# A change to a kernel

A Trainium2 kernel in raw Bass. Each change is traced through the code before it is run; then its result is given, and at the end why.

## The inputs

The reference program's inputs, by name, type and shape:

~~~text
x: float32 [8, 256, 512]
ctx_2048: float32 [8, 256, 512]
mask_Bx1x2048_bf1: bool [8, 1, 512]
mask_1x1xSxS2_fc1: float32 [1, 1, 256, 256]
mask_Bx1xSxS2_ff1: float32 [8, 1, 256, 256]
L0_xattn_Wq: float32 [256, 256]
L0_xattn_bq: float32 [256]
L0_xattn_Wk: float32 [256, 256]
L0_xattn_bk: float32 [256]
L0_xattn_Wv: float32 [256, 256]
L0_xattn_bv: float32 [256]
L1_xattn_ln1_s: float32 [512]
L1_xattn_ln1_b: float32 [512]
L1_xattn_w_qkv: float32 [512, 1536]
L1_xattn_b_qkv: float32 [1536]
L1_xattn_w_ao: float32 [512, 512]
L1_xattn_b_ao: float32 [512]
L1_xattn_ln2_s: float32 [512]
L1_xattn_ln2_b: float32 [512]
L1_xattn_w_q: float32 [512, 512]
L1_xattn_b_q: float32 [512]
L1_xattn_w_kv: float32 [512, 1024]
L1_xattn_b_kv: float32 [1024]
L1_xattn_w_co: float32 [512, 512]
L1_xattn_b_co: float32 [512]
L1_xattn_ln3_s: float32 [512]
L1_xattn_ln3_b: float32 [512]
L1_xattn_w1: float32 [512, 2048]
L1_xattn_b1: float32 [2048]
L1_xattn_w2: float32 [2048, 512]
L1_xattn_b2: float32 [512]
~~~

## The kernel

This version passes the check below. Parts that the changes do not touch are left out, as marked.

~~~python
from contextlib import ExitStack
import numpy as np
import concourse.bass as bass
from concourse import mybir
F32 = mybir.dt.float32
F32R = mybir.dt.float32r
U8 = mybir.dt.uint8
ALU = mybir.AluOpType
ACT = mybir.ActivationFunctionType
AX = mybir.AxisListType.X
P = 128
NB = 8
S = 256
D = 512
NH = 16
SB = S // P
DC = D // P
HG = 4
NG = NH // HG
QD = P // HG
# ... lines 21 to 28 left out
DMA = 16
NEG_LO, IS_LOW, ONE_AT, FAR_AT, FAR_OFF = range(5)
class Count:
    def __init__(self, sem, per, before=0):
        self.sem, self.per, self.before = sem, per, before
# ... lines 34 to 48 left out
def keep_rows(eng, links, g, batch, s, rows, six, two):
    eng.bn_stats(six[:], rows).then_inc(links.sem, 1)
    eng.wait_ge(links.sem, links.after())
    eng.tensor_scalar(g["X"][:, batch, s, :], rows, 1.0, None, ALU.mult)
    eng.bn_aggr(two[:], six[:]).then_inc(links.sem, 1)
    eng.wait_ge(links.sem, links.after())
    eng.tensor_scalar(g["moments"][:, batch, s, :], two[:], 1.0, None, ALU.mult).then_inc(links.sem, 1)
# ... lines 56 to 66 left out
def layer0(nc, d, g):
    GROUPS = NB * NG
    LAG = 12
    RING, PROBS, OUTS = 4, 4, 3
    FINISH = 5
    X, ident, row, moments, ps = g["X"], g["ident"], g["row"], g["moments"], g["ps"]
    SC, ST, VB, MB = 0, 4, 6, 7
# ... lines 74 to 87 left out
    with ExitStack() as ctx:
        def sb(name, shape, dt=F32):
            return ctx.enter_context(nc.sbuf_tensor(name, shape, dt))
        def sem(name):
            return g["whole"].enter_context(nc.semaphore("l0_" + name))
        w0 = sb("w0", [P, SB, 2 * D + S])
        b0 = sb("b0", [P, 2, NG])
        bv0 = sb("bv0", [P, S])
# ... lines 96 to 107 left out
        nmax = sb("nmax", [P, 2, DC, HG])
# ... lines 109 to 113 left out
        rz = sb("rz", [P, SB, D])
# ... lines 115 to 125 left out
        wq, wk, wv = w0[:, :, 0:D], w0[:, :, D:2 * D], w0[:, :, 2 * D:2 * D + S]
        wide_rows = wide[:].rearrange("p j (h r) -> p j h r", h=HG)
        s_set = sem("set")
# ... lines 129 to 132 left out
        s_b0 = sem("b0")
# ... lines 134 to 148 left out
        s_ones = sem("ones")
        s_z = sem("z")
        s_rz = sem("rz")
# ... lines 152 to 168 left out
        def rows_of(n):
            return slice(QD * n, QD * (n + 1))
        with nc.Block() as block:
            @block.sync
            def _(eng):
                def load(b):
                    eng.dma_start(c_in[:, b % 2, :, :], d["ctx"][b].rearrange("(h p) t -> p h t", p=P)).then_inc(s_load[b % 2], DMA)
                    eng.dma_start(X[:, b, :, :], d["x"][b].rearrange("(h p) t -> p h t", p=P)).then_inc(s_load[b % 2], DMA)
                def regroup(n):
                    b, G, p = n // (2 * NG), n // 2 % NG, n % 2
                    eng.wait_ge(s_vout, n + 1)
                    if G == 0 and p == 0 and b >= 2:
                        eng.wait_ge(s_fin, FINISH * (b - 2) + 3)
                    for k in range(2):
                        head = HG * G + 2 * p + k
                        at = HD0 * (head % (NH // 2))
                        base = 2 * QD * k
                        eng.dma_start(d["sums0"][b % 2, head:head + 1, :], v_out[base + 2 * HD0:base + 2 * HD0 + 1, n % OUTS, :])\
                           .then_inc(s_re[n % OUTS], DMA)
# ... lines 188 to 195 stand in the diff
                load(1)
                for dst, src in ((g["gb"], d["gb"]), (g["b_feat"], d["b_feat"]), (g["b1"], d["b1"]),
                                 (g["w_self"], d["w_self"])):
                    eng.dma_start(dst[:], src).then_inc(s_big, DMA)
                def shares_in(b):
                    for k in range(OUTS):
                        eng.wait_ge(s_re[k], regrouped(2 * NG * (b + 1) - 1, k))
                    eng.dma_start(z[:], d["sums0"][b % 2].rearrange("h (a e) -> (h a) e", a=P // NH)).then_inc(s_z, DMA)
                def shares_out(b):
                    eng.wait_ge(s_rz, b + 1)
                    eng.dma_start(d["shares0"][b % 2].rearrange("h (a e) -> (h a) e", a=P // NH), z[:]).then_inc(s_rd, DMA)
                    if b:
                        eng.wait_ge(s_fin, FINISH * (b - 1) + 2)
                    eng.wait_ge(s_rd, (b + 1) * DMA)
                    for c in range(SB):
                        eng.dma_start(rz[:, c, :], d["shares0"][b % 2, NH // 2 * c:NH // 2 * (c + 1), None, :]
                                      .broadcast_to([NH // 2, HD0, D])).then_inc(s_rw, DMA)
# ... lines 213 to 227 left out
            def _(eng):
                def item(name, n, parts=(0, 1)):
# ... lines 230 to 232 left out
                    bank = ps[:, MB, :]
                    b, G = n // NG, n % NG
                    if name in "qk":
                        if G == 0 and 0 in parts:
                            eng.wait_ge(s_load[b % 2], 2 * DMA * (b // 2 + 1))
                        for c in parts:
                            src = X[:, b, c, :] if name == "q" else c_in[:, b % 2, c, :]
                            mm = eng.matmul(bank, (wq if name == "q" else wk)[:, c, P * G:P * (G + 1)], src,
                                            start=(c == 0), stop=(c == SB - 1))
                    elif name == "v":
                        if n % 2 == 0:
                            eng.wait_ge(s_load[n // 2 % 2], 2 * DMA * (n // 4 + 1))
                        for t in range(DC):
                            for c in range(SB):
                                mm = eng.matmul(bank[:, P * t:P * (t + 1)], c_in[:, n // 2 % 2, c, P * t:P * (t + 1)],
                                                wv[:, c, P * (n % 2):P * (n % 2 + 1)], start=(c == 0), stop=(c == SB - 1))
                    else:
                        eng.wait_ge(s_wide, n + 1)
                        eng.matmul(bank, ident_r[:], q2[:, n % 2, :], start=True, stop=False)
                        for j in range(DC):
                            mm = eng.matmul(bank[:, P * j:P * (j + 1)], wide[:, j, :], ident_r[:], start=False,
                                            stop=(j == DC - 1))
                    if 1 in parts:
                        mm.then_inc(s_item, 1)
                def scores(N, half):
                    n, j, p = N // 8, N % 4, N % 8 // 4
                    for i in range(2):
# ... lines 260 to 262 left out
                        mm = eng.matmul(ps[:, SC + 2 * (N % 2) + i, :], lhsT[r, slot, P * j:P * (j + 1)], rhs[r, n % RING, :],
                                        start=(half == 0), stop=(half == 1))
                    if half:
                        mm.then_inc(s_score, 1)
                def turned(M, half):
                    n, c, p = M // 8, M % 4, M % 8 // 4
                    for i in range(2):
# ... lines 270 to 272 left out
                        mm = eng.matmul(ps[:, ST + i, :], lhsT[r, n % RING, P * c:P * (c + 1)], rhs[r, slot, :],
                                        start=(half == 0), stop=(half == 1))
                    if half:
                        mm.then_inc(s_st, 1)
                def weighted(M):
                    n, c, p = M // 8, M % 4, M % 8 // 4
                    b, G = n // NG, n % NG
                    if c == 0:
                        eng.wait_ge(s_sq, 2 * b + G // 2 + 1)
                        if 2 * n + p:
                            eng.wait_ge(s_vout, 2 * n + p)
                    eng.wait_ge(s_exp, M + 1)
                    for k in range(2):
# ... lines 286 to 292 stand in the diff
                    for s in range(8):
                        N = 8 * w + s
                        M = N - LAG
                        if w < GROUPS:
                            if s == 0:
                                eng.wait_ge(s_k1, w + 1)
                                eng.wait_ge(s_k2, w + 1)
                                eng.wait_ge(s_q1, w + 1)
                                eng.wait_ge(s_q2, w + 1)
                            if N >= 2:
                                eng.wait_ge(s_max, N - 1)
                            scores(N, 0)
                        if 0 <= M < 8 * GROUPS:
# ... lines 306 to 319 left out
            def _(eng):
                links = Links(s_link)
                links.start(0)
                def masks(b):
# ... lines 324 to 327 left out
                    eng.tensor_scalar(far[:], mask[:, b % 3, :], row[:, FAR_AT:FAR_AT + 1], row[:, FAR_OFF:FAR_OFF + 1],
                                      ALU.mult, ALU.add).then_inc(links.sem, 1)
                    eng.wait_ge(links.sem, links.after())
                def high_k(n):
# ... lines 332 to 334 left out
                    eng.tensor_scalar(k1[:, n % RING, :], ps[:, MB, :], b0[:, 1, n % NG:n % NG + 1], None, ALU.add)\
                       .then_inc(s_k1, 1)
                    eng.wait_ge(s_k1, n + 1)
                    eng.scalar_tensor_tensor(out=raw_k[:], in0=ps[:, MB, :], scalar=b0[:, 1, n % NG:n % NG + 1],
                                             in1=k1[:, n % RING, :].bitcast(F32), op0=ALU.add, op1=ALU.subtract)\
                       .then_inc(s_free, 1)
                def low_k(n):
                    taken(eng, "k", n)
                    eng.scalar_tensor_tensor(out=k2[:, n % RING, :], in0=raw_k[:], scalar=row[:, IS_LOW:IS_LOW + 1], in1=far[:],
                                             op0=ALU.mult, op1=ALU.add).then_inc(s_k2, 1)
                def both_q(n):
                    taken(eng, "q", n)
                    eng.scalar_tensor_tensor(out=q1[:, n % RING, :], in0=q1[:, n % RING, :].bitcast(F32),
                                             scalar=row[:, NEG_LO:NEG_LO + 1], in1=raw_q[:], op0=ALU.mult, op1=ALU.add)\
                       .then_inc(s_q1, 1)
                def maxima(N):
                    n, j, p, at = N // 8, N % 4, N % 8 // 4, SC + 2 * (N % 2)
                    eng.wait_ge(s_score, N + 1)
                    eng.tensor_reduce(nmax[:, n % 2, j, 2 * p:2 * p + 2], ps[:, at:at + 2, :], AX, ALU.max,
# ... lines 354 to 364 left out
                def values(n):
# ... lines 366 to 370 left out
                    eng.tensor_tensor(v[:, :, half, 0:HD0],
                                      ps[:, MB, :].rearrange("p (c h e) -> p c h e", c=DC, e=HD0),
                                      bv0[:, P * hf:P * (hf + 1)].rearrange("p (h e) -> p h e", e=HD0)[:, None, :, :]
                                      .broadcast_to([P, DC, NH // 2, HD0]), ALU.add).then_inc(s_free, 1)
                def masked_x(b, h):
# ... lines 376 to 378 left out
                    eng.tensor_tensor_reduce(X[:, b, h, :], X[:, b, h, :], mask[:, b % 3, :], 1.0, 0.0, ALU.mult, ALU.add,
                                             sums[:, b, 0, h:h + 1]).then_inc(links.sem, 1)
                    eng.wait_ge(links.sem, links.after())
                def squares_of_x(b, h):
                    eng.tensor_tensor_reduce(scrap[:], X[:, b, h, :], X[:, b, h, :], 1.0, 0.0,
                                             ALU.mult, ALU.add, sums[:, b, 1, h:h + 1]).then_inc(links.sem, 1)
                    eng.wait_ge(links.sem, links.after())
                def moments_of_x(b):
                    eng.reciprocal(cnt[:, b, 1:2], cnt[:, b, 0:1]).then_inc(links.sem, 1)
# ... lines 388 to 397 left out
                def shares(b):
                    eng.wait_ge(s_z, DMA * (b + 1))
                    eng.reciprocal(z[:], z[:]).then_inc(s_rz, 1)
# ... lines 401 to 403 left out
                def normal_x(b):
                    eng.wait_ge(s_root, b + 1)
                    eng.reciprocal(x_var[:, b, :], x_var[:, b, :]).then_inc(links.sem, 1)
                    eng.wait_ge(links.sem, links.after())
                    for h in range(SB):
                        ins = eng.tensor_scalar(X[:, b, h, :], X[:, b, h, :], x_mean[:, b, h:h + 1], x_var[:, b, h:h + 1],
                                                ALU.subtract, ALU.mult)
                    ins.then_inc(s_xn, 1)
                def last_mask(b, h):
                    eng.wait_ge(s_fin, FINISH * (b + 1))
                    eng.tensor_tensor(X[:, b, h, :], X[:, b, h, :], mask[:, b % 3, :], ALU.mult).then_inc(links.sem, 1)
                    eng.wait_ge(links.sem, links.after())
                    eng.bn_stats(six[:], X[:, b, h, :]).then_inc(links.sem, 1)
                    eng.wait_ge(links.sem, links.after())
# ... lines 418 to 424 stand in the diff
                eng.wait_ge(s_bits, DMA)
                masks(0)
                high_k(0)
                low_k(0)
                both_q(0)
                for w in range(GROUPS + 6):
                    for s in range(8):
                        if w < GROUPS:
                            maxima(8 * w + s)
                        if w + 1 < GROUPS:
                            if s == 3:
                                both_q(w + 1)
# ... lines 437 to 466 left out
            def _(eng):
                def exponentials(M):
# ... lines 469 to 471 left out
                    eng.activation(prob[:, M % PROBS, :, :], ps[:, ST:ST + 2, :], ACT.Exp).then_inc(s_exp, 1)
                def take_q(n):
# ... lines 474 to 478 left out
                    G = n % NG
                    eng.activation(raw_q[:], ps[:, MB, :], ACT.Identity, bias=b0[:, 0, G:G + 1], scale=float(HD0) ** -0.5)
                    eng.activation(q1[:, n % RING, :], ps[:, MB, :], ACT.Identity, bias=b0[:, 0, G:G + 1],
                                   scale=float(HD0) ** -0.5).then_inc(s_free, 1)
                def second_q(n):
# ... lines 484 to 486 left out
                    eng.activation(q2[:, n % 2, :], raw_q[:], ACT.Identity, bias=row[:, ONE_AT:ONE_AT + 1],
                                   scale=row[:, IS_LOW:IS_LOW + 1]).then_inc(s_q2, 1)
                def take_turn(n):
# ... lines 490 to 492 left out
                    eng.activation(q2m[:, n % 2, :], ps[:, MB, :], ACT.Copy).then_inc(s_free, 1)
                def take_values(n):
# ... lines 495 to 497 left out
                    eng.activation(v_out[:, n % OUTS, :], ps[:, VB, :], ACT.Copy).then_inc(s_vout, 1)
# ... lines 499 to 528 left out
            def _(eng):
# ... lines 530 to 534 left out
                def finish_shares(b, k):
                    if k == 0:
# ... lines 537 to 539 left out
                        eng.tensor_tensor(mean_a[:], mean_in[:, b % 2, :, :], rz[:], ALU.mult).then_inc(s_fin, 1)
                    else:
                        eng.tensor_tensor(second[:, b % 2, :, :], second[:, b % 2, :, :], rz[:], ALU.mult).then_inc(s_fin, 1)
# ... lines 543 to 546 left out
                def finish_x(b, k):
                    if k == 0:
                        eng.wait_ge(s_xn, b + 1)
                        eng.tensor_tensor(X[:, b, :, :], X[:, b, :, :], std_a[:], ALU.mult).then_inc(s_fin, 1)
                    else:
                        eng.wait_ge(s_fin, FINISH * b + 4)
                        eng.tensor_tensor(X[:, b, :, :], X[:, b, :, :], mean_a[:], ALU.add).then_inc(s_fin, 1)
                eng.memset(wide[:].bitcast(F32), 0.0).then_inc(s_zero, 1)
                eng.wait_ge(s_ones, 1)
                for w in range(GROUPS + 6):
                    b = w // NG
                    if w == 0:
                        squares(0)
                    if w % NG == 3 and 0 <= b - 1 < NB:
                        finish_shares(b - 1, 0)
                        finish_shares(b - 1, 1)
                        finish_variance(b - 1)
                    if w % NG == 0 and 0 < b < NB:
                        squares(2 * b)
                    if w % NG == 0 and 0 <= b - 2 < NB:
                        finish_x(b - 2, 0)
                        finish_x(b - 2, 1)
                    if w % NG == 2 and b < NB:
# ... lines 570 to 576 stand in the diff
    def weights_of(run):
        w, wo = (g["w_self"], g["wo_self"]) if run < NB else (g["w_cross"], g["w_cross"][:, :, 3 * D:4 * D])
        return {"q": w[:, :, 0:D], "k": w[:, :, D:2 * D], "v": w[:, :, 2 * D:3 * D], "out": wo}
    def item_at(run, m):
        if m == 1 and run < RUNS:
            return ("v", 1, run)
        if m in (3, 5) and run:
            return ("out", m // 5, run - 1)
        at = {7: ("q", 0), 9: ("k", 0), 11: ("q", 1), 13: ("k", 1), 15: ("v", 0)}
        if m in at and run + 1 < RUNS:
            return at[m] + (run + 1,)
        return None
    items = [x + (0,) for x in AHEAD] + [item_at(run, m) for run in range(RUNS + 1) for m in range(STEPS)
                                         if (run < RUNS or m in (3, 5)) and item_at(run, m)]
    number = {x: n for n, x in enumerate(items)}
    with ExitStack() as ctx:
        def sb(name, shape, dt=F32):
            return ctx.enter_context(nc.sbuf_tensor("at_" + name, shape, dt))
        def sem(name):
            return g["whole"].enter_context(nc.semaphore("at_" + name))
        mask = sb("mask", [P, NB + 1, SB, S])
        off = sb("off", [P, SB, S])
        ctxT = sb("ctxT", [P, DC, S])
        xn = sb("xn", [P, SB, D])
        xT = sb("xT", [P, DC, S])
        low = sb("low", [P, 2, 2, S], F32R)
        high = sb("high", [P, 2, 2, S], F32R)
        q_stack = sb("q_stack", [3 * QD, HG, NG, S], F32R)
        k_stack = sb("k_stack", [3 * QD, HG, NG, S], F32R)
        v = sb("v", [P, SB, D])
        t = sb("t", [P, 2, 2, S])
        nmax = sb("nmax", [P, 4, 2])
# ... lines 609 to 616 stand in the diff
        six = sb("six", [P, 6])
        two = sb("two", [P, 2])
        s_rows = sem("rows")
        s_wo = sem("wo")
        s_w = sem("w")
        s_in = sem("in")
        s_ctx = sem("ctx")
        s_var = sem("var")
        s_root = sem("root")
        s_rstd = sem("rstd")
        s_xn = sem("xn")
        s_turned = sem("turned")
# ... lines 629 to 644 left out
        s_rz = sem("rz")
        s_sums = sem("sums")
        s_taken = sem("taken")
# ... lines 648 to 657 left out
        def stack(eng, run, name, n, parts):
            k = 0 if name == "q" else 1
            eng.wait_ge(s_lo, 4 * run + 2 * n + k + 1)
            dst, done = (q_stack, k_stack)[k], (s_third if parts == (2,) else s_stack)[name, n]
            for a in parts:
                src = ((high, low, high) if name == "q" else (high, high, low))[a]
                for h in range(HG):
                    eng.dma_start(dst[QD * a:QD * (a + 1), h, 2 * n:2 * n + 2, :].bitcast(F32),
                                  src[QD * h:QD * (h + 1), k, :, :].bitcast(F32)).then_inc(done, DMA)
        def stacked(eng, run, name, n):
            eng.wait_ge(s_stack[name, n], 2 * HG * DMA * (run + 1))
            eng.wait_ge(s_third[name, n], HG * DMA * (run + 1))
        with nc.Block() as block:
# ... lines 671 to 691 left out
            def _(eng):
                def scores(run, m):
                    T, j, p = m // 4, m // 2 % 2, m % 2
# ... lines 695 to 697 left out
                    for i in range(2):
                        mm = eng.matmul(ps[:, SC + p, S * i:S * (i + 1)], q_stack[:, 2 * p + i, T, P * j:P * (j + 1)],
                                        k_stack[:, 2 * p + i, T, :], start=True, stop=True)
                    mm.then_inc(s_score, 1)
                def turn(run, m):
                    if m >= 2:
                        copied(eng, run, m - 2)
                    elif run:
                        copied(eng, run - 1, STEPS - 1)
                    for i in range(2):
                        for c in range(SB):
                            k = SB * i + c
                            mm = eng.transpose(ps[:, PT + m % 2, P * k:P * (k + 1)], prob[:, m % 2, i, P * c:P * (c + 1)],
                                               ident[:])
                    mm.then_inc(s_turn, 1)
                def pv(run, u):
                    T, j = u // 2, u % 2
# ... lines 715 to 717 left out
                    if j == 0 and (run or T >= 2):
                        eng.wait_ge(s_norm, NG * run + T - 1)
                    for c in range(SB):
                        for k in range(HG):
                            mm = eng.matmul(ps[QD * k:QD * (k + 1), OB + T % 2, P * j:P * (j + 1)],
                                            v[:, c, QD * (HG * T + k):QD * (HG * T + k + 1)], probT[:, u % 2, k, c, :],
                                            start=(c == 0), stop=(c == SB - 1))
                    mm.then_inc(s_pv, 1)
                def item(name, n, run, parts=(0, 1)):
# ... lines 727 to 729 left out
                    bank = ps[:, IB, :]
# ... lines 731 to 737 left out
                    src = xT if name == "q" or run < NB else ctxT
                    if name in "qk":
                        for T in parts:
                            for c in range(DC):
                                mm = eng.matmul(bank[:, S * T:S * (T + 1)], w[:, c, P * (2 * n + T):P * (2 * n + T + 1)],
                                                src[:, c, :], start=(c == 0), stop=(c == DC - 1))
                    elif name == "v":
                        for s in parts:
                            for c in range(DC):
                                mm = eng.matmul(bank[:, S * s:S * (s + 1)], src[:, c, P * s:P * (s + 1)],
                                                w[:, c, S * n:S * (n + 1)], start=(c == 0), stop=(c == DC - 1))
                    else:
# ... lines 750 to 753 left out
                        for T in range(NG // 2 * parts[0], NG // 2 * (parts[-1] + 1)):
                            mm = eng.matmul(bank, heads[:, T, P * n:P * (n + 1)], w[:, T, :], start=(T == 0), stop=(T == NG - 1))
                    if 1 in parts:
                        mm.then_inc(s_item, 1)
                def turn_x(run, n):
                    eng.wait_ge(s_xn, SB * (run + 1))
                    if n:
                        eng.wait_ge(s_x, 2 * run + 1)
                    for c in range(2):
                        for s in range(SB):
                            mm = eng.transpose(ps[:, TB, S * c + P * s:S * c + P * (s + 1)],
                                               xn[:, s, P * (2 * n + c):P * (2 * n + c + 1)], ident[:])
                    mm.then_inc(s_turned, 1)
                def turn_sums(run, T):
                    if T == 0 and run + 1 < RUNS:
# ... lines 769 to 781 stand in the diff
                    item(name, n, 0)
                scores(0, 0)
                scores(0, 1)
                item(*AHEAD[4], 0)
                for run in range(RUNS):
                    for m in range(STEPS):
                        eng.wait_ge(s_exp, STEPS * run + m + 1)
                        if m + 2 < STEPS:
                            scores(run, m + 2)
                        elif run + 1 < RUNS:
                            scores(run + 1, m + 2 - STEPS)
                        turn(run, m)
                        if m % 2 == 0 and m:
# ... lines 795 to 811 stand in the diff
            def _(eng):
                links = Links(s_link)
                links.start(0)
                def mask_off(n):
                    eng.tensor_scalar(off[:], mask[:, n, :, :], -1.0, 1.0, ALU.mult, ALU.add).then_inc(s_off, 1)
                    eng.wait_ge(s_off, 2 * n + 1)
                    eng.tensor_scalar(off[:], off[:], OFF, None, ALU.mult).then_inc(s_off, 1)
                    eng.wait_ge(s_off, 2 * n + 2)
                def mask_of(run):
                    return 0 if run < NB else run - NB + 1
                def maxima(run, m):
                    i, j, at = m % 2, m // 2 % 2, STEPS * run + m
                    eng.wait_ge(s_score, at + 1)
                    eng.scalar_tensor_tensor(out=t[:, i, :, :], in0=ps[:, SC + i, :].rearrange("p (h k) -> p h k", h=2), scalar=-SCALE,
                                             in1=mask[:, mask_of(run), j, :][:, None, :].broadcast_to([P, 2, S]),
# ... lines 827 to 832 left out
                def variances(layer, n, first, last):
                    eng.tensor_scalar(rstd[:, layer, first:last, :], moments[:, first:last, :, 1], EPS, None, ALU.add)\
                       .then_inc(s_var, 1)
                def reciprocals(layer, n, first, last):
                    eng.wait_ge(s_root, n + 1)
                    eng.reciprocal(rstd[:, layer, first:last, :], rstd[:, layer, first:last, :]).then_inc(s_rstd, 1)
                    eng.wait_ge(s_rstd, n + 1)
                def layer_norm(run):
                    b = run % NB
                    for s in range(SB):
                        eng.tensor_scalar(xn[:, s, :], X[:, b, s, :], moments[:, b, s, 0:1],
                                          rstd[:, run // NB, b, s:s + 1], ALU.subtract, ALU.mult).then_inc(s_xn, 1)
# ... lines 845 to 848 left out
                def values(run, n):
# ... lines 850 to 853 left out
                    eng.tensor_tensor(v[:, :, S * n:S * (n + 1)], ps[:, IB, :].rearrange("p (s e) -> p s e", s=SB),
                                      b_v[:, None, :].broadcast_to([P, SB, S]), ALU.add).then_inc(s_free, 1)
                def residual(run, s):
                    made(eng, "out", s, run)
                    eng.tensor_tensor(part[:], ps[:, IB, :], g["b_row"][:, 2 * (run // NB) + 1, :], ALU.add).then_inc(s_free, 1)
                    taken(eng, "out", s, run)
                    eng.tensor_tensor(part[:], X[:, run % NB, s, :], part[:], ALU.add).then_inc(s_part, 1)
# ... lines 861 to 873 left out
                for run in range(RUNS):
                    for m in range(STEPS):
                        u, T = m // 2, m // 4
                        if m + 2 < STEPS:
                            maxima(run, m + 2)
                        elif run + 1 < RUNS:
                            if m + 2 == STEPS and run + 1 >= NB:
                                eng.wait_ge(s_max, STEPS * (run + 1))
                                if run + 1 == NB:
                                    eng.wait_ge(s_in, NB * DMA)
                                mask_off(run + 1 - NB + 1)
                            maxima(run + 1, m + 2 - STEPS)
                        if m % 4 == 0:
                            eng.wait_ge(s_turn, STEPS * run + m + 1)
                            if run or u >= 2:
                                eng.wait_ge(s_pv, UNITS * run + u - 1)
                            eng.tensor_copy(probT[:, u % 2, 2 * (m % 2):2 * (m % 2) + 2, :, :]
                                            .rearrange("p h c q -> p (h c q)"), ps[:, PT + m % 2, :]).then_inc(s_cpv, 1)
# ... lines 892 to 899 stand in the diff
                            else:
                                eng.wait_ge(s_turned, 2)
                            layer_norm(run + 1)
                        if m == 1:
                            values(run, 1)
                        if m in (5, 7) and run:
                            keep_rows(eng, links, g, (run - 1) % NB, m // 2 - 2, part[:], six, two)
                        if m in (3, 5) and run:
                            residual(run - 1, m // 2 - 1)
                        if (run, m) == (NB - 2, 9):
                            variances(1, 1, 0, NB - 2)
                        if (run, m) == (NB - 2, 11):
                            reciprocals(1, 1, 0, NB - 2)
                        if (run, m) == (NB + 1, 9):
                            variances(1, 2, NB - 2, NB)
                        if (run, m) == (NB + 1, 11):
                            reciprocals(1, 2, NB - 2, NB)
                        if m == 15 and run + 1 < RUNS:
# ... lines 918 to 924 stand in the diff
                            eng.tensor_tensor(heads[:, G, :], ps[:, OB + G % 2, 0:S], rz_wide[:], ALU.mult).then_inc(s_norm, 1)
                        if m in (7, 9, 11, 13) and run + 1 < RUNS:
                            high_parts(run + 1, "kq"[m // 2 % 2], (m - 7) // 4)
                for s in range(SB):
                    residual(RUNS - 1, s)
                    keep_rows(eng, links, g, NB - 1, s, part[:], six, two)
            @block.scalar
            def _(eng):
                def probabilities(run, m):
                    T, j, p = m // 4, m // 2 % 2, m % 2
                    eng.wait_ge(s_max, STEPS * run + m + 1)
                    for i in range(2):
                        ins = eng.activation(prob[:, m % 2, i, :], t[:, p, i, :], ACT.Exp, scale=-1.0,
                                             bias=nmax[:, m % 4, i:i + 1],
                                             accum_out=z[:, T % 2, j, 2 * p + i:2 * p + i + 1])
                    ins.then_inc(s_exp, 1)
                def take(name, n, run):
                    made(eng, name, n, run)
                    k, layer = 0 if name == "q" else 1, run // NB
                    if n:
                        stacked(eng, run, name, 0)
                    elif run:
                        stacked(eng, run - 1, name, 1)
                    for T in range(2):
                        ins = eng.activation(low[:, k, T, :].bitcast(F32), ps[:, IB, S * T:S * (T + 1)], ACT.Identity,
                                             bias=g["b_feat"][:, 2 * layer + k, 2 * n + T:2 * n + T + 1])
                    ins.then_inc(s_free, 1)
                def take_x(run, n):
                    eng.wait_ge(s_turned, 2 * run + n + 1)
                    gb = g["gb"][:, run // NB, :, :]
                    for c in range(2):
# ... lines 956 to 966 stand in the diff
                def roots(layer, n, first, last):
                    eng.wait_ge(s_var, n + 1)
                    eng.activation(rstd[:, layer, first:last, :], rstd[:, layer, first:last, :], ACT.Sqrt).then_inc(s_root, 1)
                roots(0, 0, 0, NB)
                take_x(0, 0)
                take_x(0, 1)
                take("q", 0, 0)
                take("k", 0, 0)
                take("q", 1, 0)
                probabilities(0, 0)
                take("k", 1, 0)
                for run in range(RUNS):
                    for m in range(STEPS):
                        u = m // 2
                        if run or m:
                            eng.wait_ge(s_turn, STEPS * run + m)
                        if m + 1 < STEPS:
                            probabilities(run, m + 1)
                        elif run + 1 < RUNS:
                            probabilities(run + 1, 0)
                        if m % 4:
                            eng.wait_ge(s_turn, STEPS * run + m + 1)
                            if run or u >= 2:
                                eng.wait_ge(s_pv, UNITS * run + u - 1)
                            eng.activation(probT[:, u % 2, 2 * (m % 2):2 * (m % 2) + 2, :, :]
                                           .rearrange("p h c q -> p (h c q)"), ps[:, PT + m % 2, :], ACT.Copy)\
                               .then_inc(s_cpa, 1)
                        if m % 4 == 1 and m > 1:
                            take_spread(run, m // 4 - 1)
                        if m in (2, 3) and run + 1 < RUNS:
                            take_x(run + 1, m - 2)
# ... lines 998 to 1005 stand in the diff
                            roots(1, 2, NB - 2, NB)
                    take_spread(run, NG - 1)
            @block.gpsimd
            def _(eng):
                for run in range(RUNS):
                    for n in range(2):
                        for k in range(2):
                            if run:
                                eng.wait_ge(s_score, STEPS * (run - 1) + 8 * n + 8)
                            eng.wait_ge(s_hi, 4 * run + 2 * n + k + 1)
                            eng.tensor_tensor(low[:, k, :, :], low[:, k, :, :].bitcast(F32), high[:, k, :, :].bitcast(F32),
                                              ALU.subtract).then_inc(s_lo, 1)
                            stack(eng, run, "qk"[k], n, (2,))
def roots_of_variances(eng, g, s_var, s_root, links):
    rstd = g["rstd"][:, 2, :, :]
    eng.tensor_scalar(rstd, g["moments"][:, :, :, 1], EPS, None, ALU.add).then_inc(s_var, 1)
    eng.wait_ge(s_root, 1)
    eng.reciprocal(rstd, rstd).then_inc(links.sem, 1)
    eng.wait_ge(links.sem, links.after())
def mlp(nc, d, g):
    X, ident, moments, rstd, ps = g["X"], g["ident"], g["moments"], g["rstd"][:, 2, :, :], g["ps"]
    NI = FC // 2
    RING = 2
    TURN = 3
    XB, HB, YB = 0, 2, 4
    with ExitStack() as ctx:
        def sb(name, shape, dt=F32):
            return ctx.enter_context(nc.sbuf_tensor("mlp_" + name, shape, dt))
        def sem(name):
            return g["whole"].enter_context(nc.semaphore("mlp_" + name))
# ... lines 1036 to 1073 left out
        with nc.Block() as block:
            @block.tensor
            def _(eng):
                def turn(batch, n, first):
# ... lines 1078 to 1080 left out
                    for c in range(2):
                        for s in range(SB):
                            mm = eng.transpose(ps[:, XB + n, S * c + P * s:S * c + P * (s + 1)],
                                               xn[:, s, P * (2 * n + c):P * (2 * n + c + 1)], ident[:])
                    mm.then_inc(s_xt.sem, 1)
                def hidden(batch, n, first):
# ... lines 1087 to 1092 left out
                    for i in range(2):
                        col = slice(P * (2 * n + i), P * (2 * n + i + 1))
                        terms = [(w, x, c) for c in range(DC) for w, x in ((w1_hi, x_hi), (w1_hi, x_lo), (w1_lo, x_hi))]
                        for k, (w, x, c) in enumerate(terms):
                            mm = eng.matmul(ps[:, HB + n % 2, S * i:S * (i + 1)], w[:, c, col], x[:, c, :],
                                            start=(k == 0), stop=(k == len(terms) - 1))
                    mm.then_inc(s_h.sem, 1)
                def output(batch, n, first):
# ... lines 1101 to 1106 left out
                    for k, (h, w, i) in enumerate(terms):
                        for s in range(SB):
                            mm = eng.matmul(ps[:, YB + s, :], h[:, n % RING, i, P * s:P * (s + 1)], w[:, 2 * n + i, :],
                                            start=(n == 0 and k == 0), stop=(n == NI - 1 and k == len(terms) - 1))
                    mm.then_inc(s_y.sem, 1)
# ... lines 1112 to 1124 left out
            def _(eng):
                def take_x(batch, first):
                    if not first:
                        eng.wait_ge(s_x_lo.sem, s_x_lo.at(batch - 1, 1))
                    for n in range(2):
                        eng.wait_ge(s_xt.sem, s_xt.at(batch, n + 1))
                        for c in range(2):
                            ins = eng.activation(xT[:, 2 * n + c, :], ps[:, XB + n, S * c:S * (c + 1)], ACT.Identity,
# ... lines 1133 to 1135 left out
                def high_weights(n):
                    for k, hi in enumerate((share1(w1_hi, n), share2(w2_hi, n))):
                        eng.wait_ge(s_w_in[k][n % 2], (n // 2 + 1) * DMA)
                        eng.activation(hi, share_in(k, n), ACT.Copy).then_inc(s_w_hi, 1)
                eng.wait_ge(s_var, 1)
                eng.activation(rstd, rstd, ACT.Sqrt).then_inc(s_root, 1)
# ... lines 1142 to 1144 left out
                def batch_items(batch, first, last):
                    for n in range(NI):
# ... lines 1147 to 1152 left out
                        for i in range(2):
                            ins = eng.activation(h[:, n % RING, i, :], ps[:, HB + n % 2, S * i:S * (i + 1)],
# ... lines 1155 to 1166 left out
            def _(eng):
                def layer_norm(batch):
                    for s in range(SB):
                        eng.tensor_scalar(xn[:, s, :], X[:, batch, s, :], moments[:, batch, s, 0:1],
                                          rstd[:, batch, s:s + 1], ALU.subtract, ALU.mult).then_inc(s_xn.sem, 1)
# ... lines 1172 to 1198 left out
                def batch_items(batch, first, last):
# ... lines 1200 to 1212 left out
                    for s in range(SB):
                        eng.tensor_tensor(res[:, s, :], ps[:, YB + s, :], b2[:], ALU.add)\
                           .then_inc(s_part.sem, 1)
                    for s in range(SB):
                        eng.wait_ge(s_part.sem, s_part.at(batch, s + 1))
                        eng.tensor_tensor(res[:, s, :], res[:, s, :], X[:, batch, s, :], ALU.add).then_inc(s_res.sem, 1)
# ... lines 1219 to 1230 left out
                        eng.wait_ge(s_res.sem, s_res.at(batch, s + 1))
                        eng.dma_start(d["out"][batch].rearrange("(s p) n -> p s n", p=P)[:, s, :], res[:, s, :])\
                           .then_inc(s_out.sem, DMA)
                every_batch(eng, batch_out)
                eng.wait_ge(s_out.sem, s_out.at(NB - 1, SB * DMA))
def build(nc, d):
    with ExitStack() as ctx:
        g = {"whole": ctx}
        g["ps"] = ctx.enter_context(nc.psum_tensor("ps", [P, 8, 512], F32))
        def keep(until, name, shape):
            g[name] = until.enter_context(nc.sbuf_tensor(name, shape, F32))
        keep(ctx, "X", [P, NB, SB, D])
# ... lines 1243 to 1249 stand in the diff
        keep(ctx, "b1", [P, FC])
        with ExitStack() as attentions:
            keep(attentions, "w_self", [P, DC, 3 * D])
            layer0(nc, d, g)
            keep(attentions, "b_row", [P, 4, D])
            keep(attentions, "wo_self", [P, DC, D])
            keep(attentions, "w_cross", [P, DC, 4 * D])
            attention(nc, d, g)
        mlp(nc, d, g)
def kernel(**inputs):
    import concourse.bacc as bacc
    from concourse.bass_utils import run_bass_kernel_spmd
    a = {name: np.asarray(x) for name, x in inputs.items()}
# ... lines 1263 to 1266 left out
    def by_partition(b):
        return b.reshape(-1, P).T
    def along_columns(b):
        return np.broadcast_to(b, (P, b.shape[0]))
    def twice(w):
        w = w.reshape(w.shape[0], NH, 1, HD0)
        return np.concatenate([w, w], 2).reshape(w.shape[0], D)
    where = np.arange(P) % QD
    row = np.zeros((P, 5), np.float32)
    row[:, NEG_LO] = np.where(where >= HD0, -1.0, 0.0)
    row[:, IS_LOW] = np.where(where < HD0, 1.0, 0.0)
    row[:, ONE_AT] = np.where(where == HD0, 1.0, 0.0)
    row[:, FAR_AT] = np.where(where == HD0, FAR, 0.0)
    row[:, FAR_OFF] = np.where(where == HD0, -FAR, np.where((where == HD0 + 1) | (where == HD0 + 2), 1.0, 0.0))
    arrays = {
        "x": a["x"],
        "ctx": a["ctx_2048"],
        "ctxT": a["ctx_2048"].transpose(0, 2, 1),
        "mask0": a["mask_Bx1x2048_bf1"].view(np.uint8),
        "mask_self": a["mask_1x1xSxS2_fc1"],
        "mask_cross": a["mask_Bx1xSxS2_ff1"],
        "w0": rows_to_partitions(np.concatenate([twice(L0["Wq"].T), twice(L0["Wk"].T), L0["Wv"].T], 1)),
        "b0": np.stack([by_partition(twice(L0[k][None])[0]) for k in ("bq", "bk")], 1),
        "bv0": along_columns(L0["bv"]),
        "w_self": rows_to_partitions(L1["w_qkv"]),
        "wo_self": rows_to_partitions(L1["w_ao"]),
        "w_cross": rows_to_partitions(np.concatenate([L1["w_q"], L1["w_kv"], L1["w_co"]], 1)),
        "w1": rows_to_partitions(L1["w1"]),
        "w2": rows_to_partitions(L1["w2"]),
        "gb": np.stack([np.stack([by_partition(L1[f"ln{n}_{k}"]) for k in "sb"], 1) for n in (1, 2, 3)], 1),
        "b_feat": np.stack([by_partition(b) for b in (L1["b_qkv"][0:D], L1["b_qkv"][D:2 * D], L1["b_q"], L1["b_kv"][0:D])], 1),
        "b_row": np.stack([along_columns(b) for b in (L1["b_qkv"][2 * D:], L1["b_ao"], L1["b_kv"][D:], L1["b_co"])], 1),
# ... lines 1299 to 1305 stand in the diff
    nc = bacc.Bacc("TRN2", target_bir_lowering=False, num_devices=1)
    d = {name: nc.dram_tensor("in_" + name, x.shape, mybir.dt.from_np(x.dtype), kind="ExternalInput").ap()
         for name, x in arrays.items()}
    d["sums0"] = nc.dram_tensor("sums0", (2, NH, D), F32, kind="Internal").ap()
    d["shares0"] = nc.dram_tensor("shares0", (2, NH, D), F32, kind="Internal").ap()
    d["out"] = nc.dram_tensor("out", (NB, S, D), F32, kind="ExternalOutput").ap()
    build(nc, d)
    arrays = {"in_" + name: x for name, x in arrays.items()}
    return run_bass_kernel_spmd(nc, [arrays], core_ids=[0]).results[0]["out"]
~~~

## The check

Each version is built for the chip and then run in the instruction-level simulator with its race detector on. The run must end, and the outputs must be finite and agree with the reference within bounds. A version can fail by a data race, a semaphore race, a deadlock, NaN or inf, wrong values, a read of memory that it has not written, or a refusal by the build. The simulator fills memory that was never written with NaN and refuses most reads of bytes that still belong to an earlier tile.

## Change 1, to the kernel above

~~~diff
--- before.py
+++ after.py
@@ -188,8 +188,7 @@
                         for j, dst in enumerate((mean_in, second)):
                             eng.dma_start(dst[at:at + HD0, b % 2, G // 2, :], v_out[base + HD0 * j:base + HD0 * (j + 1), n % OUTS, :])\
                                .then_inc(s_re[n % OUTS], DMA)
-                for dst, src in ((w0, d["w0"]), (b0, d["b0"]), (row, d["row"]), (ident, d["ident"]), (bv0, d["bv0"]),
-                                 (g["sel"], d["sel"])):
+                for dst, src in ((w0, d["w0"]), (b0, d["b0"]), (row, d["row"]), (ident, d["ident"]), (bv0, d["bv0"])):
                     eng.dma_start(dst[:], src).then_inc(s_set, DMA)
                 load(0)
                 eng.dma_start(m_in[:], d["mask0"].rearrange("b o t -> o b t").broadcast_to([P, NB, D])).then_inc(s_bits, DMA)
@@ -286,7 +285,7 @@
                         mm = eng.matmul(ps[2 * QD * k:2 * QD * (k + 1), VB, :], v[:, c, HG * G + 2 * p + k, :],
                                         prob[:, M % PROBS, k, :], start=(c == 0), stop=(c == DC - 1))
                     mm.then_inc(s_pv, 1)
-                eng.wait_ge(s_set, 6 * DMA)
+                eng.wait_ge(s_set, 5 * DMA)
                 item("k", 0)
                 item("q", 0)
                 for w in range(GROUPS + 3):
@@ -418,7 +417,7 @@
                     eng.bn_aggr(two[:], six[:]).then_inc(links.sem, 1)
                     eng.wait_ge(links.sem, links.after())
                     eng.tensor_scalar(moments[:, b, h, :], two[:], 1.0, None, ALU.mult)
-                eng.wait_ge(s_set, 6 * DMA)
+                eng.wait_ge(s_set, 5 * DMA)
                 eng.tensor_scalar(b0[:, 0, :], b0[:, 0, :], float(HD0) ** -0.5, None, ALU.mult).then_inc(s_b0, 1)
                 eng.memset(v[:, :, :, 2 * HD0:4 * HD0], 1.0).then_inc(s_ones, 1)
                 eng.tensor_copy(ident_r[:], ident[:])
@@ -570,7 +569,7 @@
                         squares(2 * b + 1)
 def attention(nc, d, g):
     STEPS, UNITS, RUNS = 16, 8, 2 * NB
-    X, ident, sel, moments, rstd, ps = g["X"], g["ident"], g["sel"], g["moments"], g["rstd"], g["ps"]
+    X, ident, moments, rstd, ps = g["X"], g["ident"], g["moments"], g["rstd"], g["ps"]
     SC, PT, OB, IB, TB = 0, 2, 4, 6, 7
     SCALE = float(HD1) ** -0.5
     AHEAD = [("q", 0), ("k", 0), ("v", 0), ("q", 1), ("k", 1)]
@@ -609,8 +608,7 @@
         prob = sb("prob", [P, 2, 2, S])
         probT = sb("probT", [P, 2, HG, SB, P])
         z = sb("z", [P, 2, SB, HG])
-        rz = sb("rz", [P, SB * HG])
-        rzT = sb("rzT", [HG, S])
+        rz = sb("rz", [P, SB, HG, QD])
         rz_wide = sb("rz_wide", [P, S])
         heads = sb("heads", [P, NG, S])
         part = sb("part", [P, D])
@@ -769,13 +767,11 @@
                         eng.wait_ge(s_x, 2 * run + 4)
                     eng.wait_ge(s_rz, NG * run + T + 1)
                     if run or T:
-                        eng.wait_ge(s_taken, 2 * (NG * run + T))
+                        eng.wait_ge(s_taken, NG * run + T)
                     for j in range(SB):
-                        mm = eng.transpose(ps[0:HG, TB, P * j:P * (j + 1)], rz[:, HG * j:HG * (j + 1)], ident[:])
+                        mm = eng.transpose(ps[:, TB, P * j:P * (j + 1)],
+                                           rz[:, j, :, :].rearrange("p h e -> p (h e)"), ident[:])
                     mm.then_inc(s_sums, 1)
-                def spread_sums(run, T):
-                    eng.wait_ge(s_taken, 2 * (NG * run + T) + 1)
-                    eng.matmul(ps[:, TB, 0:S], sel[:], rzT[:], start=True, stop=True).then_inc(s_sums, 1)
                 turn_x(0, 0)
                 turn_x(0, 1)
                 for name, n in AHEAD[:4]:
@@ -795,17 +791,15 @@
                             pv(run, m // 2 - 1)
                         if m in (2, 3) and run + 1 < RUNS:
                             if m == 2 and run:
-                                eng.wait_ge(s_taken, 2 * NG * run)
+                                eng.wait_ge(s_taken, NG * run)
                             turn_x(run + 1, m - 2)
                         for part, step in enumerate((m + 1, m)):
                             if step % 2 and item_at(run, step):
                                 item(*item_at(run, step), (part,))
                         if m % 4 == 1 and m > 1:
-                            spread_sums(run, m // 4 - 1)
-                        if m % 4 == 0 and m or m == STEPS - 1:
-                            turn_sums(run, (m - 1) // 4)
+                            turn_sums(run, m // 4 - 1)
                     pv(run, UNITS - 1)
-                    spread_sums(run, NG - 1)
+                    turn_sums(run, NG - 1)
                 item("out", 0, RUNS - 1)
                 item("out", 1, RUNS - 1)
             @block.vector
@@ -892,8 +886,8 @@
                         if m % 4 == 3:
                             eng.wait_ge(s_exp, STEPS * run + m + 1)
                             if T or run:
-                                eng.wait_ge(s_sums, 2 * (NG * run + T) - 1)
-                            eng.reciprocal(rz[:], z[:, T % 2, :, :].rearrange("p j h -> p (j h)")).then_inc(s_rz, 1)
+                                eng.wait_ge(s_sums, NG * run + T)
+                            eng.reciprocal(rz[:], z[:, T % 2, :, :][:, :, :, None].broadcast_to([P, SB, HG, QD])).then_inc(s_rz, 1)
                         if m == 0 and run + 1 < RUNS:
                             if run:
                                 eng.wait_ge(s_turned, 2 * run + 2)
@@ -918,7 +912,7 @@
                             values(run + 1, 0)
                         if (m % 4 == 2 and m > 2) or m == STEPS - 1:
                             G = NG - 1 if m == STEPS - 1 else T - 1
-                            eng.wait_ge(s_taken, 2 * (NG * run + G) + 2)
+                            eng.wait_ge(s_taken, NG * run + G + 1)
                             eng.wait_ge(s_pv, UNITS * run + 2 * G + 2)
                             if G == 0 and run:
                                 made(eng, "out", 1, run - 1)
@@ -956,11 +950,8 @@
                         ins = eng.activation(xT[:, 2 * n + c, :], ps[:, TB, S * c:S * (c + 1)], ACT.Identity,
                                              bias=gb[:, 1, 2 * n + c:2 * n + c + 1], scale=gb[:, 0, 2 * n + c:2 * n + c + 1])
                     ins.then_inc(s_x, 1)
-                def take_sums(run, T):
-                    eng.wait_ge(s_sums, 2 * (NG * run + T) + 1)
-                    eng.activation(rzT[:], ps[0:HG, TB, 0:S], ACT.Copy).then_inc(s_taken, 1)
                 def take_spread(run, T):
-                    eng.wait_ge(s_sums, 2 * (NG * run + T) + 2)
+                    eng.wait_ge(s_sums, NG * run + T + 1)
                     if T or run:
                         eng.wait_ge(s_norm, NG * run + T)
                     eng.activation(rz_wide[:], ps[:, TB, 0:S], ACT.Copy).then_inc(s_taken, 1)
@@ -998,8 +989,6 @@
                         x = item_at(run, m)
                         if x and x[0] in "qk":
                             take(*x)
-                        if m % 4 == 0 and m or m == STEPS - 1:
-                            take_sums(run, (m - 1) // 4)
                         if (run, m) == (NB - 2, 9):
                             roots(1, 1, 0, NB - 2)
                         if (run, m) == (NB + 1, 9):
@@ -1243,7 +1232,6 @@
         keep(ctx, "moments", [P, NB, SB, 2])
         keep(ctx, "rstd", [P, 3, NB, SB])
         keep(ctx, "ident", [P, P])
-        keep(ctx, "sel", [HG, P])
         keep(ctx, "row", [P, 5])
         keep(ctx, "gb", [P, 3, 2, DC])
         keep(ctx, "b_feat", [P, 4, DC])
@@ -1299,7 +1287,6 @@
         "b2": along_columns(L1["b2"]),
         "b1": by_partition(L1["b1"]),
         "ident": np.eye(P, dtype=np.float32),
-        "sel": np.kron(np.eye(HG), np.ones((1, QD))).astype(np.float32),
         "row": row,
     }
     arrays = {name: np.ascontiguousarray(x) for name, x in arrays.items()}
~~~

### Trace

1. The diff, hunk by hunk.
- Layer 0 sync: `g["sel"]` leaves the `s_set` load list.
- Layer 0 tensor and vector: `s_set` wait drops from `6 * DMA` to `5 * DMA`.
- Attention header: `sel` is no longer unpacked.
- Buffers: `rz` goes from `[P, SB * HG]` to `[P, SB, HG, QD]`; `rzT` goes.
- Tensor: `turn_sums` transposes two 128x128 blocks into `ps[:, TB, :]`; `spread_sums` goes; `s_taken` waits are halved.
- Tensor loop: the m==2 wait becomes `NG * run`; `turn_sums` moves to the old `spread_sums` places.
- Vector: the `s_sums` wait becomes `NG * run + T`; `reciprocal` reads a broadcast of `z`; the `s_taken` wait before `heads` becomes `NG * run + G + 1`.
- Scalar: `take_sums` and its calls go; the `take_spread` wait changes.
- Build and host: the `sel` buffer and array go.

2. Load count. The new tuple holds w0, b0, row, ident and bv0: five DMAs of 16, so 80 in all. Both printed waits ask for 80, the full count, so no partial completion can satisfy them. The Trainium skill (DMA: Bandwidth & Descriptors) says only the full increment means all data has landed. Any `s_set` wait on a left-out line is not visible and is not guessed at. No printed line still names `sel`: the `keep`, the unpacking, the matmul and the array all go.

3. Space. `rz` grows from 32 B to 2*4*32*4 = 1024 B per partition. `rzT` (1024 B) and `sel` (512 B) disappear. The net is a drop of 544 B, and no other buffer grows.

4. Operand legality. `z[:, T % 2, :, :]` is [P, 2, 4]; a trailing `None` and `broadcast_to` give [P, 2, 4, 32], the shape of `rz[:]`. That is a partition dim and three free dims, the last with step 0. The SBUF page allows a 4-D layout with element steps, and `values` in layer 0 already issues a three-free-dim operand with zero steps. A source may repeat; only the output must name each element once, and `rz[:]` is dense.
The transpose input `rz[:, j, :, :]` rearranged to "p (h e)" is contiguous [128, 128] fp32; the identity is fp32 [128, 128] and the output is `ps[:, TB, P*j:P*(j+1)]`, 128 by 128. `turn_x` uses the same form into the same bank. Two transposes fill 256 fp32 columns of one bank. The second may clear the bank's written bits but not the data (PSUM page), and nothing accumulates in TB. Legal.

5. Values. The output at partition 32h+e, column 128j+q is rz[q, j, h, e] = 1/z[q, j, h]. The old path made rzT[h, 128j+q] and multiplied by `sel`, whose row h is one on 32h..32h+31: the same layout. `pv` puts head k on partitions 32k, and `probabilities` puts head 2p+i into that z column, so h matches k. `ident` is loaded in layer 0 and kept for the whole kernel.

6. Counts of `s_sums` and `s_taken`. Per T there is now one `mm.then_inc(s_sums, 1)` and one `then_inc(s_taken, 1)`. In run 0, T=0 brings `s_sums` to 1 and `take_spread(0, 0)` waits for 1. In run 7, T=2, it waits for 31: 28 earlier ones plus three. The last, run 15 T=3, waits for 64, and 64 increments exist. `heads` waits for `NG * run + G + 1`, which is 64 at the end. Each semaphore has one incrementing engine in the printed lines.

7. Is `rz` overwritten while TensorE still reads it? At m=4T+3 vector waits for `s_sums` >= `NG * run + T`. For T=1, run 0, that is 1: the transposes of T=0 have completed. For T=0, run 1, it is 4: T=3 of run 0. The wait covers exactly the previous reader. The transposes wait for `s_rz` >= `NG * run + T + 1`, so they read the new values.

8. Is TB overwritten while ScalarE reads it? `turn_sums` waits for `s_taken` >= `NG * run + T`, so the previous `take_spread` has finished. At T=0 with a following run it also waits for `s_x` >= 2*run+4, the count reached by `take_x(run+1, 1)`. At m==2 of run 1, `turn_x(2, 0)` waits for `s_taken` >= 4: `take_spread(0, 3)` is the fourth. In the last run there is no `turn_x`, and T=0 waits for `s_taken` >= 60. No overlap of a TensorE write with a read in this bank.

9. The removed `take_sums` carried a wait. Did it protect `z`? `probabilities` writes `z[:, T % 2]`, two buffers deep, with no printed wait on `s_rz`. For T=2, ScalarE first writes z[:, 0] in `probabilities(run, 8)`, issued at its m=7. At its m=5 it has already run `take_spread(run, 0)`, which waits for the transposes of T=0, which waited for `s_rz`, hence for the reciprocal that read z[:, 0]. Across runs, `probabilities(run+1, 0)` is issued at m=15, after `take_spread(run, 2)` at m=13. For z[:, 1] in run+1 the write comes at m=3, after `take_spread(run, 3)` at the end of the previous run. The remaining wait is late but still in time.

10. `rz_wide`: `take_spread` waits for `s_norm` >= `NG * run + T`, the previous multiply; the multiply waits for the new `s_taken`. With one buffer and one handshake, each write follows its reader.

11. Can the engines cycle now that `turn_sums` is later? In run 0 at m=5, TensorE issues scores(7), turn(5), then `turn_sums(0, 0)`. It needs `s_rz` 1 (vector m=3) and `s_x` 4 (scalar m=3). Vector m=3 needs only `s_exp` 4 for the reciprocal. Scalar m=5 copies probT after turn(5), then waits for `s_sums` 1. Vector m=6 then gets `s_taken` 1. At m=9, `turn_sums(0, 1)` needs `s_taken` 1 (scalar m=5) and `s_rz` 2 (vector m=7, which needs `s_sums` 1 from m=5). Scalar m=9 needs `s_norm` 1 from vector m=6, whose pv count of 2 comes from TensorE m=4. In later runs vector m=6 also needs "out" 1, which TensorE issues at m=5 before `turn_sums`.

12. End of a run. TensorE does pv(run, 7), then `turn_sums(run, 3)`: it needs `s_taken` 4*run+3 (scalar m=13) and `s_rz` 4*run+4 (vector m=15). That reciprocal needs `s_sums` 4*run+3 from TensorE m=13 and comes before vector's `s_taken` wait in the same trip. pv(run, 7) needs ScalarE's copy at m=15, which precedes `take_spread(run, 3)`. Vector's `values(run + 1, 0)` at m=15 needs an item TensorE issues at m=15 before pv. Every edge points to an earlier place; no cycle closes. The final "out" items come after `turn_sums(15, 3)`.

13. Weighing. The riskiest access is the write of `z` by `probabilities` after `take_sums` has gone. It is closed by `eng.wait_ge(s_sums, NG * run + T + 1)` in `take_spread`, which runs two trips before that buffer's first rewrite. The next riskiest, the overwrite of `rz`, is closed by vector's `s_sums` wait. What remains is an unseen `s_set` wait or a builder objection to the broadcast operand, neither shown by the code. The forecast is a pass.

Verdict before the run: it passes the check (chance of passing: 90 in 100).

### Result

The version passed the check. It also gave the right result on a Trainium2 chip.

## Why change 1 passed

A near version deadlocked:

~~~text
DeadlockException: Deadlock detected!
simulate(): machine quiescent with 10 timeline(s) still parked — deadlock:
  The program has branches, so an instruction said to be still to come may never run.
  Core 0: DVE is stuck at I-4819 (TensorScalarPtr, kernel.py:421): l0_set (Sem100) is 80 and must be >= 96. Everything found on this core that adds to it has run; SP I-56 (DMACopy, kernel.py:192) is the last in program order.
  Core 0: PL is stuck at I-7583 (EventSemaphore, just before kernel.py:533): l0_ones (Sem122) is 0 and must be >= 1. DVE I-4820 (Memset, kernel.py:422) would add 1, but comes 1 instruction after I-4819, where DVE is stuck.
[cut]
~~~

From that version to this one:

~~~diff
--- before.py
+++ after.py
@@ -418,5 +418,5 @@
                     eng.wait_ge(links.sem, links.after())
                     eng.tensor_scalar(moments[:, b, h, :], two[:], 1.0, None, ALU.mult)
-                eng.wait_ge(s_set, 6 * DMA)
+                eng.wait_ge(s_set, 5 * DMA)
                 eng.tensor_scalar(b0[:, 0, :], b0[:, 0, :], float(HD0) ** -0.5, None, ALU.mult).then_inc(s_b0, 1)
                 eng.memset(v[:, :, :, 2 * HD0:4 * HD0], 1.0).then_inc(s_ones, 1)
~~~

The change drops `(g["sel"], d["sel"])` from the layer 0 load list, leaving w0, b0, row, ident and bv0. With one `.then_inc(s_set, DMA)` each and `DMA = 16`, `s_set` reaches at most 80. Every consumer count must fall with it. This version does so in both printed places, `eng.wait_ge(s_set, 5 * DMA)` on the tensor and the vector engine, so each wait is met, and only when all five loads have landed.

The near version differs in one line: the vector engine still had `eng.wait_ge(s_set, 6 * DMA)`. Its message reports `l0_set` at 80 where at least 96 is required, with DVE stuck at I-4819 and every increment already run. The next DVE instruction, the `memset` that increments `s_ones`, never runs, so PL stays at `l0_ones` 0. The deciding rule, that a wait above the total of all increments never ends, comes from the code's arithmetic and the message.

The later handshake holds too: `take_spread` waits for `NG * run + T + 1`, one `s_sums` increment per T, and thereby also orders the rewrite of `z` after the reciprocal that read it.

The trace in hindsight. The forecast was right. Step 2 decided it: five loads of 16 make 80, and both printed `s_set` waits ask for 80, exactly what the near version lacked on the vector engine. Steps 6 to 12 close the other risks: 64 increments of `s_sums` and of `s_taken` over 16 runs, and the reuse of `rz`, TB, `z` and `rz_wide`. 

Step 2 left open an `s_set` wait on a left-out line, and step 13 a builder objection to the broadcast operand; the pass settles both for this check, and the chip run gave the right result.

To carry over. When a change removes one DMA from a list whose loads share a semaphore, recount the total and lower the wait on every engine that uses it; one wait left at the old count never ends and also holds up engines waiting on the stuck one.
